# A change to a kernel

A Trainium2 kernel in Tile. Each change is traced through the code before it is run; then its result is given, and at the end why.

## The inputs

The reference program's inputs, by name, type and shape:

~~~text
x: float32 [2708, 128]
adj: float32 [2708, 2708]
L0_gnn_W: float32 [128, 128]
L0_gnn_b: float32 [128]
L1_gnn_W: float32 [128, 128]
L1_gnn_a: float32 [1, 256]
L2_gnn_weight: float32 [128, 128]
L2_gnn_bias: float32 [128]
L3_gnn_node_weight: float32 [256, 128]
L3_gnn_node_bias: float32 [128]
L3_gnn_edge_weight: float32 [128, 128]
L3_gnn_edge_bias: float32 [128]
~~~

## The kernel

This version passes the check below. Parts that the changes do not touch are left out, as marked.

~~~python
from contextlib import ExitStack
import concourse.bass as bass
import concourse.tile as tile
from concourse import mybir
from concourse.masks import make_identity
from concourse._compat import with_exitstack
F32 = mybir.dt.float32
BF16 = mybir.dt.bfloat16
I32 = mybir.dt.int32
AF = mybir.ActivationFunctionType
ALU = mybir.AluOpType
AX = mybir.AxisListType
N = 2708
F = 128
P = 128
NT = (N + P - 1) // P
# ... lines 17 to 23 stand in the diff
NFE = NF + 1
CAP = 126
DSTEP = CAP // SB
GM = 26
BIG = 3.0e38
RC_MAX = 10.0
MAXNORM = 1.0 - 0.004
MIN_NORM = 1e-15
MIN_NORM2 = 1e-30
LN_EPS = 1e-5
def rows(t):
    return min(P, N - t * P)
def width(b):
    return min(BW, N - b * BW)
def tiles(b):
    return range(b * (BW // P), min(NT, (b + 1) * (BW // P)))
@with_exitstack
def kernel_body(
    ctx: ExitStack,
    tc: tile.TileContext,
    xT: bass.AP,
# ... lines 45 to 57 left out
):
    nc = tc.nc
    const = ctx.enter_context(tc.tile_pool(name="const", bufs=1))
    res_pool = ctx.enter_context(tc.tile_pool(name="res", bufs=1))
    big = ctx.enter_context(tc.tile_pool(name="big", bufs=1))
    blk = ctx.enter_context(tc.tile_pool(name="blk", bufs=2))
    col = ctx.enter_context(tc.tile_pool(name="col", bufs=1))
    psum = ctx.enter_context(tc.tile_pool(name="psum", bufs=1, space=bass.MemoryType.PSUM))
    ident = const.tile([P, P], F32, tag="ident", name="ident")
    make_identity(nc, ident)
    ones = const.tile([P, P], F32, tag="ones", name="ones")
# ... lines 69 to 92 left out
    unit0 = iota("unit0", 2, 0, -1, 1)
    nc.gpsimd.tensor_scalar(unit0, unit0, 0.0, None, op0=ALU.is_equal)
# ... lines 95 to 115 left out
    w2T_s = load_const(w2T, [P, F], "w2T_s")
    b2_s = load_const(b2.partition_broadcast(P), [P, F], "b2_s")
    w3_s = const.tile([P, 3 * F], F32, tag="w3_s", name="w3_s")
# ... lines 119 to 121 left out
    b3n_s = load_const(b3n.partition_broadcast(P), [P, F], "b3n_s")
    b3e_s = load_const(b3e.partition_broadcast(P), [P, F], "b3e_s")
    def acc_tile(b, name):
        return psum.tile([P, BW], F32, tag=f"acc{b}", name=name)
    def ps_tile(name):
        return psum.tile([P, BW], F32, tag="ps", name=name, bufs=2)
    def big_tile(tag, name, node_major=True, bufs=1):
        shape = [P, NT, F] if node_major else [P, NP]
        return big.tile(shape, F32, tag=tag, name=name, bufs=bufs)
    def bslice(b):
        return slice(b * BW, b * BW + width(b))
    resident = {}
    def stream_pool():
        return tc.tile_pool(name="stream", bufs=3)
    def a_row(pool, k):
        if k in resident:
            return resident[k]
        if k < RES:
            t = res_pool.tile([P, N], F32, tag=f"res{k}", name=f"res{k}")
            resident[k] = t
        else:
            t = pool.tile([P, N], F32, tag="as", name=f"as{k}")
        nc.sync.dma_start(out=t[: rows(k), :], in_=adjT[k * P : k * P + rows(k), :])
        return t
    def column_sums(dst, sq, b, w_col):
        for t in tiles(b):
            o = t * P - b * BW
            nc.tensor.matmul(dst[:, t : t + 1], lhsT=sq[:, o : o + P], rhs=w_col, start=True, stop=True)
    def square_block(src, b, name):
        sq = blk.tile([P, BW], F32, tag="sq", name=name)
        w = width(b)
        if w % P:
            nc.gpsimd.memset(sq[:, w : len(tiles(b)) * P], 0.0)
        nc.scalar.activation(sq[:, :w], src, AF.Square)
        return sq
    def bcast_block(src, b, name):
        ps = ps_tile(name)
        for t in tiles(b):
            o = t * P - b * BW
            nc.tensor.transpose(ps[:, o : o + P], src[:, t : t + 1].to_broadcast([P, P]), ident)
        return ps
    def node_major_products(rhs, n, evict):
        per = BW // n
        for t0 in range(0, NT, per):
            m = min(per, NT - t0)
            ps = ps_tile(f"nm{t0}")
            for u in range(m):
                nc.tensor.matmul(
                    ps[:, u * n : (u + 1) * n],
                    lhsT=x[:, (t0 + u) * P : (t0 + u + 1) * P],
                    rhs=rhs,
                    start=True,
                    stop=True,
                )
            evict(t0, m, ps[:, : m * n].rearrange("p (u n) -> p u n", n=n))
    def layernorm(s, emit=None):
        st = acc_tile(0, "ln_st")
        for b in range(NB):
            w, cs = width(b), bslice(b)
            pm = ps_tile(f"mean{b}")
            nc.tensor.matmul(pm[:, :w], lhsT=mean_w, rhs=s[:, cs], start=True, stop=True)
            nc.vector.tensor_sub(s[:, cs], s[:, cs], pm[:, :w])
            sq = square_block(s[:, cs], b, f"lnsq{b}")
            column_sums(st, sq, b, mean_w[:, 0:1])
        rstd = col.tile([P, NT], F32, tag="rstd", name="rstd")
        root = nc.scalar.activation(rstd, st[:, :NT], AF.Sqrt, bias=eps_c)
        nc.vector.reciprocal(rstd, rstd)
        for b in range(NB):
            w, cs = width(b), bslice(b)
            pr = bcast_block(rstd, b, f"lnr{b}")
            nc.vector.tensor_mul(x[:, cs], s[:, cs], pr[:, :w])
            if emit is not None:
                emit(cs)
        return root
    def c_tile(name, n=NT):
        return col.tile([P, n], F32, tag=name, name=name)
    def clipped_norm(name, src, n=NT):
        t = c_tile(name, n)
        nc.vector.tensor_scalar(t, src, MIN_NORM2, None, op0=ALU.max)
        nc.scalar.activation(t, t, AF.Sqrt)
        return t
    def proj_scale(name, norm, n=NT):
        t = c_tile(name, n)
        nc.vector.tensor_scalar(t, norm, MAXNORM, None, op0=ALU.max)
        nc.vector.reciprocal(t, t)
        nc.vector.tensor_scalar(t, t, MAXNORM, None, op0=ALU.mult)
        return t
    def artanh(name, z0):
# ... lines 210 to 215 left out
        nc.scalar.activation(lg, lg, AF.Ln)
        w = c_tile(name + "w")
        nc.vector.tensor_mul(w, z, z)
        ser = c_tile(name + "s")
        nc.vector.tensor_scalar(ser, w, 1.0 / 19.0, None, op0=ALU.mult)
        for d in (17, 15, 13, 11, 9, 7, 5, 3):
            nc.vector.scalar_tensor_tensor(ser, ser, 1.0 / d, w, op0=ALU.add, op1=ALU.mult)
        nc.vector.scalar_tensor_tensor(ser, ser, 1.0, z, op0=ALU.add, op1=ALU.mult)
        nc.vector.scalar_tensor_tensor(ser, z, 0.3, ser, op0=ALU.is_lt, op1=ALU.mult)
        nc.vector.tensor_scalar(w, z, 0.3, 0.5, op0=ALU.is_ge, op1=ALU.mult)
        nc.vector.tensor_mul(lg, lg, w)
        nc.vector.tensor_add(ser, ser, lg)
        return ser
    def divided(name, a, b, n=NT):
        t = c_tile(name, n)
        nc.vector.reciprocal(t, b)
        nc.vector.tensor_mul(t, a, t)
        return t
    def multiplied(name, a, b, n=NT):
        t = c_tile(name, n)
        nc.vector.tensor_mul(t, a, b)
# ... lines 237 to 243 stand in the diff
            slices, uacc = {}, {}
            def leaky_exp(t):
                nc.vector.scalar_tensor_tensor(t, t, 0.01, t, op0=ALU.mult, op1=ALU.max)
                nc.scalar.activation(t, t, AF.Exp)
            def prepare(i):
                b, j = steps[i]
                w, jw = width(b), rows(j)
                if j == 0:
                    pr = ps_tile(f"rb{b}")
                    nc.tensor.matmul(
                        pr[:, :w], lhsT=w_row.to_broadcast([P, P]), rhs=x[:, bslice(b)], start=True, stop=True
                    )
                    rb[b] = lp.tile([P, BW], F32, tag="rb", name=f"rb{b}")
                    nc.scalar.copy(rb[b][:, :w], pr[:, :w])
                pc = ps_tile(f"pc{i}")
                nc.tensor.matmul(
                    pc[:, :jw], lhsT=w_col.to_broadcast([P, P]), rhs=x[:, j * P : j * P + jw], start=True, stop=True
                )
                d = lp.tile([P, NT, P], F32, tag="den", name=f"den{i}")
                for k in range(NT):
                    nc.scalar.activation(d[:, k, :jw], pc[:, :jw], AF.Identity, bias=rc[:, k, 1:2])
                leaky_exp(d[:, :, :jw])
                den[i] = d
                dt = lp.tile([P, BW], F32, tag="den_t", name=f"den_t{i}")
# ... lines 268 to 270 left out
            def numerator(i):
# ... lines 272 to 274 left out
                num = acc_tile(i % 4, f"num{i}")
# ... lines 276 to 281 left out
                            slices[k] = slp.tile([P, BW], F32, tag="sl", name=f"sl{b}_{k}")
# ... lines 283 to 288 left out
                att = lp.tile([P, BW], F32, tag="att", name=f"att{i}")
                inv = lp.tile([P, BW], F32, tag="inv", name=f"inv{i}")
# ... lines 291 to 298 left out
            def aggregate(i, att):
                b, j = steps[i]
                w, jw = width(b), rows(j)
                if j == 0:
                    uacc[b] = acc_tile(4 + b % 2, f"uacc{b}")
                nc.tensor.matmul(
                    uacc[b][:, :w], lhsT=xw[:jw, j, :], rhs=att[:jw, :w], start=(j == 0), stop=(j == NT - 1)
                )
                if j == NT - 1:
                    ut = lp.tile([P, BW], F32, tag="ut", name=f"ut{b}", bufs=1)
                    nc.vector.tensor_copy(ut[:, :w], uacc.pop(b)[:, :w])
                    pu = ps_tile(f"pu{b}")
                    for t in tiles(b):
                        o, kw = t * P - b * BW, rows(t)
                        nc.tensor.transpose(pu[:kw, o : o + P], ut[:, o : o + kw], ident)
                        nc.vector.tensor_copy(u_sb[:kw, t, :], pu[:kw, o : o + P])
            prepare(0)
            pending = None
            for i in range(len(steps)):
                if i + 1 < len(steps):
                    prepare(i + 1)
                att = numerator(i)
                if pending is not None:
# ... lines 322 to 327 stand in the diff
            at = a_row(sp, k)
            kw = rows(k)
            for b in range(NB):
                nc.tensor.matmul(
                    deg[b][0:1, : width(b)],
                    lhsT=ones[:kw, 0:1],
                    rhs=at[:kw, bslice(b)],
                    start=(k == 0),
                    stop=(k == NT - 1),
                )
            below = blk.tile([P, N], BF16, tag="below", name=f"below{k}", bufs=1)
            nc.scalar.activation(
                below[:kw, :], at[:kw, :], AF.Relu, scale=-1.0, accum_out=neg_sum[:kw, k : k + 1]
            )
        deg_row = big_tile("z1", "deg_row", node_major=False)
        nc.gpsimd.memset(deg_row[0:1, N:], 1.0)
        dps = ps_tile("dps")
        for b in range(NB):
            nc.vector.tensor_copy(deg_row[0:1, bslice(b)], deg[b][0:1, : width(b)])
            for t in tiles(b):
# ... lines 348 to 364 left out
        z = big_tile("z0", "z_l0")
# ... lines 366 to 370 left out
        acc = [acc_tile(b, f"a0_{b}") for b in range(NB)]
        for k in range(NT):
            at = a_row(sp, k)
            kw = rows(k)
            for b in range(NB):
                nc.tensor.matmul(
# ... lines 377 to 381 left out
                    skip_group_check=True,
                )
        for b in range(NB):
            for t in tiles(b):
                o, kw = t * P - b * BW, rows(t)
                nc.tensor.matmul(
# ... lines 388 to 392 left out
                    skip_group_check=True,
                )
        d_all = big_tile("z1", "d_all", node_major=False)
        s = big_tile("z2", "s0", node_major=False)
        for b in range(NB):
            w, cs = width(b), bslice(b)
# ... lines 399 to 408 left out
    w_col = w1ext[:, F : F + 1]
    w_row = w1ext[:, F + 1 : F + 2]
    xw = big_tile("z0", "xw")
    rc = col.tile([P, NT, 2], F32, tag="rc", name="rc")
    def evict_xw(t0, m, ps):
        nc.vector.tensor_copy(xw[:, t0 : t0 + m, :], ps[:, :, :F])
        nc.scalar.copy(rc[:, t0 : t0 + m, :], ps[:, :, F : F + 2])
    node_major_products(w1ext, F + 2, evict_xw)
    xw_d = tc.dram_tile([NP, F], F32, name="xw_d")
    nc.sync.dma_start(out=xw_d.rearrange("(t p) f -> p t f", p=P), in_=xw)
    r_c = c_tile("r_c")
    c_c = c_tile("c_c")
    for t, i in ((c_c, 0), (r_c, 1)):
        nc.vector.tensor_scalar(t, rc[:, :, i], RC_MAX, -RC_MAX, op0=ALU.min, op1=ALU.max)
    e1 = c_tile("e1")
    e2 = c_tile("e2")
    gj = c_tile("gj")
    nc.scalar.activation(e1, r_c, AF.Exp)
    nc.scalar.activation(e2, r_c, AF.Exp, scale=0.01)
    nc.scalar.activation(gj, c_c, AF.Exp, scale=0.99)
    negc = c_tile("negc")
# ... lines 430 to 451 stand in the diff
            rank_ps = ps_tile("rank_ps")
            for t in range(NT):
                kw = rows(t)
                o = t * P
                cm = srt([P, NP], f"cm{t}", BF16, 2, "cm")
                dg = srt([P, P], f"dgc{t}", BF16, 2, "dgc")
                rk = r_c[:kw, t : t + 1]
                nc.gpsimd.memset(cm[:kw, N:], 0.0)
                if t:
                    nc.vector.tensor_scalar(cm[:kw, :o], r_b[:kw, :o], rk, None, op0=ALU.is_gt)
                if o + P < N:
                    nc.vector.tensor_scalar(
                        cm[:kw, o + P : N], r_b[:kw, o + P : N], rk, None, op0=ALU.is_ge
                    )
                nc.vector.scalar_tensor_tensor(
                    dg[:kw, :kw], r_b[:kw, o : o + kw], rk, upper[:kw, :kw], op0=ALU.is_ge, op1=ALU.mult
                )
                nc.vector.scalar_tensor_tensor(
                    cm[:kw, o : o + kw], r_b[:kw, o : o + kw], rk, dg[:kw, :kw], op0=ALU.is_gt, op1=ALU.max
                )
                for s in range(NT):
                    nc.tensor.matmul(
# ... lines 474 to 478 left out
                        skip_group_check=True,
# ... lines 480 to 574 left out
            pos = srt(grid, "pos")
# ... lines 576 to 604 left out
            jps = ps_tile("jps")
            for dst, sl, val in ((kps, qk, vk), (jps, mj, vj)):
                for t in range(NT):
                    oh = srt([P, P], f"ohs{t}", F32, 3, "ohs")
                    nc.vector.tensor_scalar(oh, iota_0, sl[:, t : t + 1], None, op0=ALU.is_equal)
                    nc.tensor.matmul(
                        dst[:, : 3 * GM],
# ... lines 612 to 614 left out
                        stop=(t == NT - 1),
                    )
            nc.vector.tensor_copy(ks, kps[:, : 3 * GM].rearrange("p (g n) -> p g n", n=3))
            nc.vector.tensor_copy(js, jps[:, : 3 * GM].rearrange("p (g n) -> p g n", n=3))
            for h in range(2):
                fi = srt([P, GM], f"fi{h}", F32, 2, "fi")
                nc.vector.tensor_scalar(fi, ks[:, :, 0], float(h), 0.0, op0=ALU.add, op1=ALU.max)
                nc.vector.tensor_scalar(row_i[:, h, :], fi, float(2 * N - 1), None, op0=ALU.min)
            fj_i = srt([P, GM], "fj_i")
            nc.vector.tensor_scalar(fj_i, js[:, :, 0], float(N), 0.0, op0=ALU.add, op1=ALU.max)
# ... lines 625 to 648 stand in the diff
                at = a_row(sp, k)
                kw = rows(k)
                for b in range(NB):
                    o = 32 * (b % 4)
                    nc.tensor.matmul(
                        tot[b][o : o + 1, : width(b)],
                        lhsT=e1[:kw, k : k + 1],
                        rhs=at[:kw, bslice(b)],
                        start=(k == 0),
                        stop=(k == NT - 1),
                    )
# ... lines 660 to 908 stand in the diff
    import concourse.tile as _tile
    from concourse import mybir as _mybir
    from concourse.bass_utils import run_bass_kernel_spmd as _run
    a = {name: _np.asarray(v) for name, v in inputs.items()}
    laid = {
        "xT": a["x"].T,
        "adjT": a["adj"].T,
        "w0T": a["L0_gnn_W"].T,
        "b0": a["L0_gnn_b"].reshape(F, 1),
        "w1": a["L1_gnn_W"],
        "w1T": a["L1_gnn_W"].T,
        "a1": a["L1_gnn_a"].reshape(2, F).T,
# ... lines 921 to 929 left out
    for name, v in laid.items():
        v = _np.ascontiguousarray(v)
        arrays[f"in_{name}_dram"] = v
        args.append(nc.dram_tensor(f"in_{name}_dram", v.shape, _mybir.dt.from_np(v.dtype), kind="ExternalInput").ap())
    args.append(nc.dram_tensor("out_0_dram", (F, N), _mybir.dt.float32, kind="ExternalOutput").ap())
# ... lines 935 to 938 left out
~~~

## The check

Each version is built for the chip and then run in the instruction-level simulator with its race detector on. The run must end, and the outputs must be finite and agree with the reference within bounds. A version can fail by a data race, a semaphore race, a deadlock, NaN or inf, wrong values, a read of memory that it has not written, or a refusal by the build. The simulator fills memory that was never written with NaN and refuses most reads of bytes that still belong to an earlier tile. Tile gives a tile its slot at its first write; tiles of one tag take their slots in the order in which the code first writes them, while other ready work may be reordered; a deadlock over slots is found when the kernel is built. The race detector takes semaphore waits and drains, with what follows from them, as order. Queue order serves between TensorE's matmuls and transposes, except in the row-tile case below; on another engine it does not order a compute instruction's write after an earlier compute instruction's read, whatever the distance. It also counts as data races, when nothing orders them, two engines on one PSUM bank and 32-partition quadrant, reads included; two matmuls from different row tiles of one tiling mode into one bank and quadrant; and two Pool instructions in which different Q7 cores both read or both write the same 16 partitions, the cores being counted from each operand's start partition. A wait on an engine's compute instruction covers its earlier compute instructions. Most reads of SBUF or PSUM bytes last written under another tensor's name are refused, padding included.

## Change 1, to the kernel above

~~~diff
--- before.py
+++ after.py
@@ -17,7 +17,7 @@
 NP = NT * P
 BW = 512
 NB = (N + BW - 1) // BW
-RES = 4
+RES = 3
 HALF = N // 2
 SB = 18
 NF = (N + SB - 1) // SB
@@ -237,7 +237,7 @@
         return t
     def dense_attention(u_sb, xw_d, rc, w_row, w_col):
         with tc.tile_pool(name="l1", bufs=2) as lp, tc.tile_pool(name="slices", bufs=NT - RES) as slp:
-            xw = lp.tile([P, NT, F], F32, tag="xw", name="xw_again", bufs=1)
+            xw = big_tile("z1", "xw_again")
             nc.sync.dma_start(out=xw, in_=xw_d.rearrange("(t p) f -> p t f", p=P))
             steps = [(b, j) for b in range(NB) for j in range(NT)]
             den, den_t, rb = {}, {}, {}
@@ -322,6 +322,189 @@
                     aggregate(*pending)
                 pending = (i, att)
             aggregate(*pending)
+    def rest_of_net(u_sb, signed):
+        with stream_pool() as sp, tc.tile_pool(name="l3", bufs=1) as l3:
+            acc = [acc_tile(b, f"a1_{b}") for b in range(NB)]
+            for k in range(NT):
+                at = a_row(sp, k)
+                kw = rows(k)
+                for b in range(NB):
+                    nc.tensor.matmul(
+                        acc[b][:, : width(b)],
+                        lhsT=u_sb[:kw, k, :],
+                        rhs=at[:kw, bslice(b)],
+                        start=(k == 0),
+                        stop=(k == NT - 1),
+                    )
+            s = big_tile("z1", "s1", node_major=False)
+            for b in range(NB):
+                cs = bslice(b)
+                nc.vector.tensor_add(s[:, cs], acc[b][:, : width(b)], x[:, cs])
+            layernorm(s)
+            st = acc_tile(0, "xn_st")
+            for b in range(NB):
+                sq = square_block(x[:, bslice(b)], b, f"xsq{b}")
+                column_sums(st, sq, b, ones[:, 0:1])
+            xn = clipped_norm("xn", st[:, :NT])
+            mx = big_tile("z0", "mx")
+            tmp = big_tile("z2", "l2_tmp")
+            def evict_mx(t0, m, ps):
+                nc.vector.tensor_copy(mx[:, t0 : t0 + m, :], ps)
+                nc.scalar.activation(tmp[:, t0 : t0 + m, :], ps, AF.Square)
+            node_major_products(w2T_s, F, evict_mx)
+            y = const.tile([P, F], F32, tag="y", name="y")
+            ysq = const.tile([P, F], F32, tag="ysq", name="ysq")
+            y2 = c_tile("y2", 1)
+            nc.vector.tensor_mul(ysq, b2_s, b2_s)
+            nc.vector.tensor_reduce(y2, ysq, AX.X, ALU.add)
+            bn = clipped_norm("bn", y2, 1)
+            bt = c_tile("bt", 1)
+            nc.scalar.activation(bt, bn, AF.Tanh)
+            bs = multiplied("bs", divided("bq", bt, bn, 1), proj_scale("bp", bt, 1), 1)
+            nc.vector.tensor_scalar(y, b2_s, bs, None, op0=ALU.mult)
+            nc.vector.tensor_mul(ysq, y, y)
+            nc.vector.tensor_reduce(y2, ysq, AX.X, ALU.add)
+            mx2 = c_tile("mx2")
+            nc.vector.tensor_reduce(mx2, tmp, AX.X, ALU.add)
+            mxy = c_tile("mxy")
+            nc.vector.tensor_mul(tmp, mx, y.unsqueeze(1).to_broadcast([P, NT, F]))
+            nc.vector.tensor_reduce(mxy, tmp, AX.X, ALU.add)
+            mxn = clipped_norm("mxn", mx2)
+            arg = multiplied("arg", divided("ratio", mxn, xn), artanh("at", xn))
+            th = c_tile("th")
+            nc.scalar.activation(th, arg, AF.Tanh)
+            pj = proj_scale("pj", th)
+            alpha = multiplied("alpha", divided("tq", th, mxn), pj)
+            rn = multiplied("rn", th, pj)
+            x2 = multiplied("x2", rn, rn)
+            xy1 = multiplied("xy1", mxy, alpha)
+            nc.vector.tensor_scalar(xy1, xy1, 2.0, 1.0, op0=ALU.mult, op1=ALU.add)
+            dn = c_tile("dn")
+            nc.vector.scalar_tensor_tensor(dn, x2, y2, xy1, op0=ALU.mult, op1=ALU.add)
+            nc.vector.tensor_scalar(dn, dn, MIN_NORM, None, op0=ALU.max)
+            nc.vector.reciprocal(dn, dn)
+            ca = c_tile("ca")
+            nc.vector.scalar_tensor_tensor(ca, xy1, y2, alpha, op0=ALU.add, op1=ALU.mult)
+            nc.vector.tensor_mul(ca, ca, dn)
+            cb = c_tile("cb")
+            nc.vector.tensor_scalar(cb, x2, -1.0, 1.0, op0=ALU.mult, op1=ALU.add)
+            nc.vector.tensor_mul(cb, cb, dn)
+            h = big_tile("z1", "h")
+            for t in range(NT):
+                nc.scalar.activation(h[:, t, :], mx[:, t, :], AF.Copy, scale=ca[:, t : t + 1])
+                nc.vector.scalar_tensor_tensor(
+                    h[:, t, :], y, cb[:, t : t + 1], h[:, t, :], op0=ALU.mult, op1=ALU.add
+                )
+            h2 = c_tile("h2")
+            nc.scalar.activation(tmp, h, AF.Square)
+            nc.vector.tensor_reduce(h2, tmp, AX.X, ALU.add)
+            hn = clipped_norm("hn", h2)
+            hp = proj_scale("hp", hn)
+            pn = multiplied("pn", hn, hp)
+            nc.vector.tensor_scalar(pn, pn, MIN_NORM, None, op0=ALU.max)
+            fac = multiplied("fac", divided("lq", artanh("at", pn), pn), hp)
+            nc.vector.tensor_mul(h, h, fac.unsqueeze(2).to_broadcast([P, NT, F]))
+            acc = [acc_tile(b, f"a2_{b}") for b in range(NB)]
+            for k in range(NT):
+                at = a_row(sp, k)
+                kw = rows(k)
+                for b in range(NB):
+                    nc.tensor.matmul(
+                        acc[b][:, : width(b)],
+                        lhsT=h[:kw, k, :],
+                        rhs=at[:kw, bslice(b)],
+                        start=(k == 0),
+                        stop=(k == NT - 1),
+                    )
+            s = big_tile("z2", "s2", node_major=False)
+            su = ps_tile("su")
+            for b in range(NB):
+                w, cs = width(b), bslice(b)
+                sq = square_block(acc[b][:, :w], b, f"usq{b}")
+                column_sums(su, sq, b, ones[:, 0:1])
+                nc.vector.tensor_scalar(s[:, cs], acc[b][:, :w], 0.0, None, op0=ALU.max)
+                sq = square_block(s[:, cs], b, f"rsq{b}")
+                column_sums(su[:, NT : 2 * NT], sq, b, ones[:, 0:1])
+            un = clipped_norm("un", su[:, :NT])
+            vr = clipped_norm("vr", su[:, NT : 2 * NT])
+            ut_ = c_tile("utanh")
+            nc.scalar.activation(ut_, un, AF.Tanh)
+            up = proj_scale("up", ut_)
+            upn = multiplied("upn", ut_, up)
+            nc.vector.tensor_scalar(upn, upn, MIN_NORM, None, op0=ALU.max)
+            c1 = multiplied("c1", divided("uq", ut_, un), up)
+            nc.vector.tensor_mul(c1, c1, divided("ul", artanh("at", upn), upn))
+            vn = multiplied("vn", c1, vr)
+            nc.vector.tensor_scalar(vn, vn, MIN_NORM, None, op0=ALU.max)
+            vt = c_tile("vt")
+            nc.scalar.activation(vt, vn, AF.Tanh)
+            g = multiplied("g", divided("vq", vt, vn), proj_scale("vp", vt))
+            nc.vector.tensor_mul(g, g, c1)
+            for b in range(NB):
+                w, cs = width(b), bslice(b)
+                pg = bcast_block(g, b, f"pg{b}")
+                nc.vector.tensor_mul(s[:, cs], s[:, cs], pg[:, :w])
+                nc.vector.tensor_add(s[:, cs], s[:, cs], x[:, cs])
+            layernorm(s)
+            n_mask = 2 if signed else 1
+            edge = big_tile("z2", "edge")
+            nd = [l3.tile([P, NT, 3, F], BF16, tag=f"nd{n}", name=f"nd{n}") for n in range(n_mask)]
+            def evict_p(t0, m, ps):
+                nc.vector.tensor_copy(edge[:, t0 : t0 + m, :], ps[:, :, 2 * F :])
+                for n in range(n_mask):
+                    rest = blk.tile([P, F], F32, tag="rest", name=f"rest{t0}_{n}", bufs=3)
+                    for u in range(m):
+                        part = ps[:, u, n * F : (n + 1) * F]
+                        dst = nd[n][:, t0 + u]
+                        nc.scalar.copy(dst[:, 0, :], part)
+                        nc.vector.tensor_sub(rest, part, dst[:, 0, :])
+                        nc.scalar.copy(dst[:, 1, :], rest)
+                        nc.vector.tensor_sub(dst[:, 2, :], rest, dst[:, 1, :])
+            node_major_products(w3_s, 3 * F, evict_p)
+            bsum = const.tile([P, F], F32, tag="bsum", name="bsum")
+            nc.vector.tensor_add(bsum, b3n_s, b3e_s)
+            acc = [acc_tile(b, f"a3_{b}") for b in range(NB)]
+            for k in range(NT):
+                at = a_row(sp, k)
+                kw = rows(k)
+                masks = []
+                for n in range(n_mask):
+                    m = l3.tile([P, N], BF16, tag=f"mask{n}", name=f"mask{n}_{k}", bufs=3 - n_mask)
+                    op = ALU.is_lt if n else ALU.is_gt
+                    nc.vector.tensor_scalar(m[:kw, :], at[:kw, :], 0.0, None, op0=op)
+                    masks.append(m)
+                dg = blk.tile([P, P], F32, tag="dg", name=f"dg{k}")
+                nc.vector.tensor_mul(dg[:kw, :kw], at[:kw, k * P : k * P + kw], ident[:kw, :kw])
+                steps = [(edge[:kw, k, :], at)]
+                for n in range(n_mask):
+                    steps += [(nd[n][:kw, k, i, :], masks[n]) for i in range(3)]
+                for i, (w3k, m) in enumerate(steps):
+                    for b in range(NB):
+                        nc.tensor.matmul(
+                            acc[b][:, : width(b)],
+                            lhsT=w3k,
+                            rhs=m[:kw, bslice(b)],
+                            start=(k == 0 and i == 0),
+                            stop=(k == NT - 1 and i == len(steps) - 1 and b < NB - 1),
+                            skip_group_check=True,
+                        )
+                b = k * P // BW
+                o = k * P - b * BW
+                nc.tensor.matmul(
+                    acc[b][:, o : o + kw],
+                    lhsT=bsum[:kw, :],
+                    rhs=dg[:kw, :kw],
+                    start=False,
+                    stop=(k == NT - 1),
+                    skip_group_check=True,
+                )
+            s = big_tile("z0", "s3", node_major=False)
+            for b in range(NB):
+                cs = bslice(b)
+                nc.vector.scalar_tensor_tensor(
+                    s[:, cs], x[:, cs], 2.0, acc[b][:, : width(b)], op0=ALU.mult, op1=ALU.add
+                )
+            layernorm(s, emit=lambda cs: nc.sync.dma_start(out=outT[:, cs], in_=x[:, cs]))
     with stream_pool() as sp:
         deg = [acc_tile(b, f"deg{b}") for b in range(NB)]
         for k in range(NT):
@@ -430,22 +613,20 @@
     nc.vector.tensor_scalar(negc, c_c, -1.0, None, op0=ALU.mult)
     nc.vector.tensor_add(negc, negc, pad_big)
     r_b = big_tile("z2", "r_b", node_major=False)
-    q_b = big_tile("z1", "q_b", node_major=False)
-    for b in range(NB):
-        w, cs = width(b), bslice(b)
-        pr = bcast_block(r_c, b, f"rb{b}")
-        nc.vector.tensor_copy(r_b[:, cs], pr[:, :w])
-        nc.scalar.activation(q_b[:, cs], pr[:, :w], AF.Exp, scale=0.99)
     flag_i = col.tile([1, 1], I32, tag="flag_i", name="flag_i")
     with tc.tile_pool(name="grp", bufs=1) as gp:
-        w_all = gp.tile([P, GM, P], F32, tag="w_all", name="w_all")
-        xw_g = gp.tile([P, GM, F], F32, tag="xw_g", name="xw_g")
+        q_b = gp.tile([P, NP], F32, tag="q_b", name="q_b")
         suf0 = gp.tile([1, N], F32, tag="suf0", name="suf0")
         ks = gp.tile([P, GM, 3], F32, tag="ks", name="ks")
         js = gp.tile([P, GM, 3], F32, tag="js", name="js")
         inval = gp.tile([P, GM], F32, tag="inval", name="inval")
         row_i = gp.tile([P, 2, GM], I32, tag="row_i", name="row_i")
         xw_i = gp.tile([P, GM], I32, tag="xw_i", name="xw_i")
+        for b in range(NB):
+            w, cs = width(b), bslice(b)
+            pr = bcast_block(r_c, b, f"rb{b}")
+            nc.vector.tensor_copy(r_b[:, cs], pr[:, :w])
+            nc.scalar.activation(q_b[:, cs], pr[:, :w], AF.Exp, scale=0.99)
         with tc.tile_pool(name="sort", bufs=1) as st_p:
             def srt(shape, name, dt=F32, bufs=1, tag=None):
                 return st_p.tile(shape, dt, tag=tag or name, name=name, bufs=bufs)
@@ -625,24 +806,6 @@
             nc.vector.tensor_scalar(xw_i, fj_i, float(N), None, op0=ALU.min)
             nc.vector.tensor_scalar(inval, js[:, :, 2], -1.0, 1.0, op0=ALU.mult, op1=ALU.add)
             nc.vector.tensor_scalar(inval, inval, 1.0e-18, None, op0=ALU.max)
-            sc = srt([P, GM], "sc")
-            nc.vector.tensor_scalar(sc, ks[:, :, 1], -1.0, unit0[:, 0:1], op0=ALU.mult, op1=ALU.add)
-            bi = srt([P, GM], "bi")
-            nc.vector.tensor_scalar(bi, ks[:, :, 2], unit0[:, 1:2], None, op0=ALU.add)
-            nc.vector.tensor_copy(w_all[:, :, 0], sc)
-            nc.vector.tensor_copy(w_all[:, :, 1], bi)
-            for g in range(GM):
-                pg = ps_tile(f"gb{g}")
-                nc.tensor.transpose(pg[:, :P], js[:, g, 1:2].to_broadcast([P, P]), ident)
-                nc.scalar.activation(
-                    w_all[:, g, 2:], pg[:, 2:P], AF.Relu, scale=sc[:, g : g + 1], bias=bi[:, g : g + 1]
-                )
-                nc.gpsimd.indirect_dma_start(
-                    out=xw_g[:, g, :],
-                    out_offset=None,
-                    in_=xw_d,
-                    in_offset=bass.IndirectOffsetOnAxis(ap=xw_i[:, g : g + 1], axis=0),
-                )
         with tc.tile_pool(name="stream1", bufs=3) as sp:
             tot = [acc_tile(b, f"t1_{b}") for b in range(NB)]
             for k in range(NT):
@@ -660,249 +823,107 @@
             for b in range(NB):
                 o = 32 * (b % 4)
                 nc.vector.tensor_copy(suf0[0:1, bslice(b)], tot[b][o : o + 1, : width(b)])
-        adj_h = adjT.rearrange("k (h w) -> (k h) w", h=2)
-        chunks = [(0, BW), (BW, 2 * BW), (2 * BW, HALF)]
-        with tc.tile_pool(name="main", bufs=1) as mp:
-            ut = big_tile("z0", "ut", node_major=False)
-            nc.gpsimd.memset(ut[:, N:], 0.0)
-            for h in range(2):
-                h0 = h * HALF
-                uacc = [acc_tile(c, f"uacc{h}_{c}") for c in range(3)]
-                gat = {}
-                num_tags = [("acc3", 1), ("acc4", 1), ("acc5", 1), ("ps", 2), ("ps", 2)]
-                def gather(g):
-                    gat[g] = mp.tile([P, HALF], F32, tag="gat", name=f"gat{h}_{g}", bufs=4)
+        def grouped_attention(u_sb):
+            adj_h = adjT.rearrange("k (h w) -> (k h) w", h=2)
+            chunks = [(0, BW), (BW, 2 * BW), (2 * BW, HALF)]
+            with tc.tile_pool(name="main", bufs=1) as mp:
+                w_all = mp.tile([P, GM, P], F32, tag="w_all", name="w_all")
+                xw_g = mp.tile([P, GM, F], F32, tag="xw_g", name="xw_g")
+                sc = mp.tile([P, GM], F32, tag="sc", name="sc")
+                nc.vector.tensor_scalar(sc, ks[:, :, 1], -1.0, unit0[:, 0:1], op0=ALU.mult, op1=ALU.add)
+                bi = mp.tile([P, GM], F32, tag="bi", name="bi")
+                nc.vector.tensor_scalar(bi, ks[:, :, 2], unit0[:, 1:2], None, op0=ALU.add)
+                nc.vector.tensor_copy(w_all[:, :, 0], sc)
+                nc.vector.tensor_copy(w_all[:, :, 1], bi)
+                for g in range(GM):
+                    pg = ps_tile(f"gb{g}")
+                    nc.tensor.transpose(pg[:, :P], js[:, g, 1:2].to_broadcast([P, P]), ident)
+                    nc.scalar.activation(
+                        w_all[:, g, 2:], pg[:, 2:P], AF.Relu, scale=sc[:, g : g + 1], bias=bi[:, g : g + 1]
+                    )
                     nc.gpsimd.indirect_dma_start(
-                        out=gat[g],
+                        out=xw_g[:, g, :],
                         out_offset=None,
-                        in_=adj_h,
-                        in_offset=bass.IndirectOffsetOnAxis(ap=row_i[:, h, g : g + 1], axis=0),
+                        in_=xw_d,
+                        in_offset=bass.IndirectOffsetOnAxis(ap=xw_i[:, g : g + 1], axis=0),
                     )
-                def aggregate(g, att):
+                ut = big_tile("z0", "ut", node_major=False)
+                nc.gpsimd.memset(ut[:, N:], 0.0)
+                for h in range(2):
+                    h0 = h * HALF
+                    uacc = [acc_tile(c, f"uacc{h}_{c}") for c in range(3)]
+                    gat = {}
+                    num_tags = [("acc3", 1), ("acc4", 1), ("acc5", 1), ("ps", 2), ("ps", 2)]
+                    def gather(g):
+                        gat[g] = mp.tile([P, HALF], F32, tag="gat", name=f"gat{h}_{g}", bufs=4)
+                        nc.gpsimd.indirect_dma_start(
+                            out=gat[g],
+                            out_offset=None,
+                            in_=adj_h,
+                            in_offset=bass.IndirectOffsetOnAxis(ap=row_i[:, h, g : g + 1], axis=0),
+                        )
+                    def aggregate(g, att):
+                        for c, (ca, cb) in enumerate(chunks):
+                            nc.tensor.matmul(
+                                uacc[c][:, : cb - ca],
+                                lhsT=xw_g[:, g, :],
+                                rhs=att[:, ca:cb],
+                                start=(g == 0),
+                                stop=(g == GM - 1),
+                            )
+                    for g in range(3):
+                        gather(g)
+                    nc.vector.memset(gat[0][0:2, :], 0.0)
+                    nc.vector.tensor_copy(gat[0][0:1, :], suf0[0:1, h0 : h0 + HALF])
+                    pending = None
+                    for g in range(GM):
+                        if g + 3 < GM:
+                            gather(g + 3)
+                        ln_n = mp.tile([P, HALF], F32, tag="ln_n", name=f"ln{h}_{g}", bufs=2)
+                        att = mp.tile([P, HALF], F32, tag="att", name=f"att{h}_{g}", bufs=3)
+                        nc.vector.tensor_scalar(
+                            att, q_b[:, h0 : h0 + HALF], js[:, g, 1:2], 1.0, op0=ALU.mult, op1=ALU.max
+                        )
+                        for c, (ca, cb) in enumerate(chunks):
+                            tag, nb = num_tags[(3 * g + c) % 5]
+                            num = psum.tile([P, BW], F32, tag=tag, name=f"num{h}_{g}_{c}", bufs=nb)
+                            nc.tensor.matmul(
+                                num[:, : cb - ca], lhsT=w_all[:, g, :], rhs=gat[g][:, ca:cb], start=True, stop=True
+                            )
+                            if g + 1 < GM:
+                                nc.vector.tensor_copy(gat[g + 1][0:2, ca:cb], num[0:2, : cb - ca])
+                            nc.scalar.activation(
+                                ln_n[:, ca:cb],
+                                num[:, : cb - ca],
+                                AF.Ln,
+                                scale=js[:, g, 2:3],
+                                bias=inval[:, g : g + 1],
+                            )
+                        nc.scalar.activation(ln_n, ln_n, AF.Exp, scale=-1.0)
+                        nc.vector.tensor_mul(att, att, ln_n)
+                        if pending is not None:
+                            aggregate(*pending)
+                        pending = (g, att)
+                    aggregate(*pending)
                     for c, (ca, cb) in enumerate(chunks):
-                        nc.tensor.matmul(
-                            uacc[c][:, : cb - ca],
-                            lhsT=xw_g[:, g, :],
-                            rhs=att[:, ca:cb],
-                            start=(g == 0),
-                            stop=(g == GM - 1),
+                        nc.vector.tensor_copy(ut[:, h0 + ca : h0 + cb], uacc[c][:, : cb - ca])
+                for b in range(NB):
+                    pu = ps_tile(f"pu{b}")
+                    for t in tiles(b):
+                        o, kw = t * P - b * BW, rows(t)
+                        nc.tensor.transpose(pu[:, o : o + P], ut[:, t * P : (t + 1) * P], ident)
+                        nc.vector.tensor_scalar(
+                            u_sb[:kw, t, :], pu[:kw, o : o + P], e2[:kw, t : t + 1], None, op0=ALU.mult
                         )
-                for g in range(3):
-                    gather(g)
-                nc.vector.memset(gat[0][0:2, :], 0.0)
-                nc.vector.tensor_copy(gat[0][0:1, :], suf0[0:1, h0 : h0 + HALF])
-                pending = None
-                for g in range(GM):
-                    if g + 3 < GM:
-                        gather(g + 3)
-                    ln_n = mp.tile([P, HALF], F32, tag="ln_n", name=f"ln{h}_{g}", bufs=2)
-                    att = mp.tile([P, HALF], F32, tag="att", name=f"att{h}_{g}", bufs=3)
-                    nc.vector.tensor_scalar(
-                        att, q_b[:, h0 : h0 + HALF], js[:, g, 1:2], 1.0, op0=ALU.mult, op1=ALU.max
-                    )
-                    for c, (ca, cb) in enumerate(chunks):
-                        tag, nb = num_tags[(3 * g + c) % 5]
-                        num = psum.tile([P, BW], F32, tag=tag, name=f"num{h}_{g}_{c}", bufs=nb)
-                        nc.tensor.matmul(
-                            num[:, : cb - ca], lhsT=w_all[:, g, :], rhs=gat[g][:, ca:cb], start=True, stop=True
-                        )
-                        if g + 1 < GM:
-                            nc.vector.tensor_copy(gat[g + 1][0:2, ca:cb], num[0:2, : cb - ca])
-                        nc.scalar.activation(
-                            ln_n[:, ca:cb],
-                            num[:, : cb - ca],
-                            AF.Ln,
-                            scale=js[:, g, 2:3],
-                            bias=inval[:, g : g + 1],
-                        )
-                    nc.scalar.activation(ln_n, ln_n, AF.Exp, scale=-1.0)
-                    nc.vector.tensor_mul(att, att, ln_n)
-                    if pending is not None:
-                        aggregate(*pending)
-                    pending = (g, att)
-                aggregate(*pending)
-                for c, (ca, cb) in enumerate(chunks):
-                    nc.vector.tensor_copy(ut[:, h0 + ca : h0 + cb], uacc[c][:, : cb - ca])
+        flag = nc.values_load(flag_i, min_val=0, max_val=1)
+        with tc.If(flag > 0) as cmp:
+            u_sb = big_tile("z2", "u_any")
+            dense_attention(u_sb, xw_d, rc, w_row, w_col)
+            rest_of_net(u_sb, True)
+        with cmp.Else():
             u_sb = big_tile("z2", "u_sb")
-            for b in range(NB):
-                pu = ps_tile(f"pu{b}")
-                for t in tiles(b):
-                    o, kw = t * P - b * BW, rows(t)
-                    nc.tensor.transpose(pu[:, o : o + P], ut[:, t * P : (t + 1) * P], ident)
-                    nc.vector.tensor_scalar(
-                        u_sb[:kw, t, :], pu[:kw, o : o + P], e2[:kw, t : t + 1], None, op0=ALU.mult
-                    )
-    flag = nc.values_load(flag_i, min_val=0, max_val=1)
-    with tc.If(flag > 0):
-        dense_attention(u_sb, xw_d, rc, w_row, w_col)
-    with stream_pool() as sp:
-        acc = [acc_tile(b, f"a1_{b}") for b in range(NB)]
-        for k in range(NT):
-            at = a_row(sp, k)
-            kw = rows(k)
-            for b in range(NB):
-                nc.tensor.matmul(
-                    acc[b][:, : width(b)],
-                    lhsT=u_sb[:kw, k, :],
-                    rhs=at[:kw, bslice(b)],
-                    start=(k == 0),
-                    stop=(k == NT - 1),
-                )
-        s = big_tile("z1", "s1", node_major=False)
-        for b in range(NB):
-            cs = bslice(b)
-            nc.vector.tensor_add(s[:, cs], acc[b][:, : width(b)], x[:, cs])
-        layernorm(s)
-        st = acc_tile(0, "xn_st")
-        for b in range(NB):
-            sq = square_block(x[:, bslice(b)], b, f"xsq{b}")
-            column_sums(st, sq, b, ones[:, 0:1])
-        xn = clipped_norm("xn", st[:, :NT])
-        mx = big_tile("z0", "mx")
-        tmp = big_tile("z2", "l2_tmp")
-        def evict_mx(t0, m, ps):
-            nc.vector.tensor_copy(mx[:, t0 : t0 + m, :], ps)
-            nc.scalar.activation(tmp[:, t0 : t0 + m, :], ps, AF.Square)
-        node_major_products(w2T_s, F, evict_mx)
-        y = const.tile([P, F], F32, tag="y", name="y")
-        ysq = const.tile([P, F], F32, tag="ysq", name="ysq")
-        y2 = c_tile("y2", 1)
-        nc.vector.tensor_mul(ysq, b2_s, b2_s)
-        nc.vector.tensor_reduce(y2, ysq, AX.X, ALU.add)
-        bn = clipped_norm("bn", y2, 1)
-        bt = c_tile("bt", 1)
-        nc.scalar.activation(bt, bn, AF.Tanh)
-        bs = multiplied("bs", divided("bq", bt, bn, 1), proj_scale("bp", bt, 1), 1)
-        nc.vector.tensor_scalar(y, b2_s, bs, None, op0=ALU.mult)
-        nc.vector.tensor_mul(ysq, y, y)
-        nc.vector.tensor_reduce(y2, ysq, AX.X, ALU.add)
-        mx2 = c_tile("mx2")
-        nc.vector.tensor_reduce(mx2, tmp, AX.X, ALU.add)
-        mxy = c_tile("mxy")
-        nc.vector.tensor_mul(tmp, mx, y.unsqueeze(1).to_broadcast([P, NT, F]))
-        nc.vector.tensor_reduce(mxy, tmp, AX.X, ALU.add)
-        mxn = clipped_norm("mxn", mx2)
-        arg = multiplied("arg", divided("ratio", mxn, xn), artanh("at", xn))
-        th = c_tile("th")
-        nc.scalar.activation(th, arg, AF.Tanh)
-        pj = proj_scale("pj", th)
-        alpha = multiplied("alpha", divided("tq", th, mxn), pj)
-        rn = multiplied("rn", th, pj)
-        x2 = multiplied("x2", rn, rn)
-        xy1 = multiplied("xy1", mxy, alpha)
-        nc.vector.tensor_scalar(xy1, xy1, 2.0, 1.0, op0=ALU.mult, op1=ALU.add)
-        dn = c_tile("dn")
-        nc.vector.scalar_tensor_tensor(dn, x2, y2, xy1, op0=ALU.mult, op1=ALU.add)
-        nc.vector.tensor_scalar(dn, dn, MIN_NORM, None, op0=ALU.max)
-        nc.vector.reciprocal(dn, dn)
-        ca = c_tile("ca")
-        nc.vector.scalar_tensor_tensor(ca, xy1, y2, alpha, op0=ALU.add, op1=ALU.mult)
-        nc.vector.tensor_mul(ca, ca, dn)
-        cb = c_tile("cb")
-        nc.vector.tensor_scalar(cb, x2, -1.0, 1.0, op0=ALU.mult, op1=ALU.add)
-        nc.vector.tensor_mul(cb, cb, dn)
-        h = big_tile("z1", "h")
-        for t in range(NT):
-            nc.scalar.activation(h[:, t, :], mx[:, t, :], AF.Copy, scale=ca[:, t : t + 1])
-            nc.vector.scalar_tensor_tensor(
-                h[:, t, :], y, cb[:, t : t + 1], h[:, t, :], op0=ALU.mult, op1=ALU.add
-            )
-        h2 = c_tile("h2")
-        nc.scalar.activation(tmp, h, AF.Square)
-        nc.vector.tensor_reduce(h2, tmp, AX.X, ALU.add)
-        hn = clipped_norm("hn", h2)
-        hp = proj_scale("hp", hn)
-        pn = multiplied("pn", hn, hp)
-        nc.vector.tensor_scalar(pn, pn, MIN_NORM, None, op0=ALU.max)
-        fac = multiplied("fac", divided("lq", artanh("at", pn), pn), hp)
-        nc.vector.tensor_mul(h, h, fac.unsqueeze(2).to_broadcast([P, NT, F]))
-        acc = [acc_tile(b, f"a2_{b}") for b in range(NB)]
-        for k in range(NT):
-            at = a_row(sp, k)
-            kw = rows(k)
-            for b in range(NB):
-                nc.tensor.matmul(
-                    acc[b][:, : width(b)],
-                    lhsT=h[:kw, k, :],
-                    rhs=at[:kw, bslice(b)],
-                    start=(k == 0),
-                    stop=(k == NT - 1),
-                )
-        s = big_tile("z2", "s2", node_major=False)
-        su = ps_tile("su")
-        for b in range(NB):
-            w, cs = width(b), bslice(b)
-            sq = square_block(acc[b][:, :w], b, f"usq{b}")
-            column_sums(su, sq, b, ones[:, 0:1])
-            nc.vector.tensor_scalar(s[:, cs], acc[b][:, :w], 0.0, None, op0=ALU.max)
-            sq = square_block(s[:, cs], b, f"rsq{b}")
-            column_sums(su[:, NT : 2 * NT], sq, b, ones[:, 0:1])
-        un = clipped_norm("un", su[:, :NT])
-        vr = clipped_norm("vr", su[:, NT : 2 * NT])
-        ut_ = c_tile("utanh")
-        nc.scalar.activation(ut_, un, AF.Tanh)
-        up = proj_scale("up", ut_)
-        upn = multiplied("upn", ut_, up)
-        nc.vector.tensor_scalar(upn, upn, MIN_NORM, None, op0=ALU.max)
-        c1 = multiplied("c1", divided("uq", ut_, un), up)
-        nc.vector.tensor_mul(c1, c1, divided("ul", artanh("at", upn), upn))
-        vn = multiplied("vn", c1, vr)
-        nc.vector.tensor_scalar(vn, vn, MIN_NORM, None, op0=ALU.max)
-        vt = c_tile("vt")
-        nc.scalar.activation(vt, vn, AF.Tanh)
-        g = multiplied("g", divided("vq", vt, vn), proj_scale("vp", vt))
-        nc.vector.tensor_mul(g, g, c1)
-        for b in range(NB):
-            w, cs = width(b), bslice(b)
-            pg = bcast_block(g, b, f"pg{b}")
-            nc.vector.tensor_mul(s[:, cs], s[:, cs], pg[:, :w])
-            nc.vector.tensor_add(s[:, cs], s[:, cs], x[:, cs])
-        layernorm(s)
-        prods = [big_tile(tag, f"prod{n}") for n, tag in enumerate(("z0", "z1", "z2"))]
-        def evict_p(t0, m, ps):
-            for n, eng in enumerate((nc.vector.tensor_copy, nc.scalar.copy, nc.vector.tensor_copy)):
-                eng(prods[n][:, t0 : t0 + m, :], ps[:, :, n * F : (n + 1) * F])
-        node_major_products(w3_s, 3 * F, evict_p)
-        bsum = const.tile([P, F], F32, tag="bsum", name="bsum")
-        nc.vector.tensor_add(bsum, b3n_s, b3e_s)
-        with tc.tile_pool(name="l3", bufs=2) as mp:
-            acc = [acc_tile(b, f"a3_{b}") for b in range(NB)]
-            for k in range(NT):
-                at = a_row(sp, k)
-                kw = rows(k)
-                pos = mp.tile([P, N], F32, tag="pos", name=f"pos{k}")
-                neg = mp.tile([P, N], F32, tag="neg", name=f"neg{k}")
-                dg = mp.tile([P, P], F32, tag="dg", name=f"dg{k}")
-                nc.vector.tensor_scalar(pos[:kw, :], at[:kw, :], 0.0, None, op0=ALU.is_gt)
-                nc.vector.tensor_scalar(neg[:kw, :], at[:kw, :], 0.0, None, op0=ALU.is_lt)
-                nc.vector.tensor_mul(dg[:kw, :kw], at[:kw, k * P : k * P + kw], ident[:kw, :kw])
-                for n, m in ((2, at), (0, pos), (1, neg)):
-                    for b in range(NB):
-                        nc.tensor.matmul(
-                            acc[b][:, : width(b)],
-                            lhsT=prods[n][:kw, k, :],
-                            rhs=m[:kw, bslice(b)],
-                            start=(k == 0 and n == 2),
-                            stop=(k == NT - 1 and n == 1 and b < NB - 1),
-                            skip_group_check=True,
-                        )
-                b = k * P // BW
-                o = k * P - b * BW
-                nc.tensor.matmul(
-                    acc[b][:, o : o + kw],
-                    lhsT=bsum[:kw, :],
-                    rhs=dg[:kw, :kw],
-                    start=False,
-                    stop=(k == NT - 1),
-                    skip_group_check=True,
-                )
-            s = mp.tile([P, N], F32, tag="pos", name="s3")
-            for b in range(NB):
-                cs = bslice(b)
-                nc.vector.scalar_tensor_tensor(
-                    s[:, cs], x[:, cs], 2.0, acc[b][:, : width(b)], op0=ALU.mult, op1=ALU.add
-                )
-            layernorm(s, emit=lambda cs: nc.sync.dma_start(out=outT[:, cs], in_=x[:, cs]))
+            grouped_attention(u_sb)
+            rest_of_net(u_sb, False)
 def kernel(**inputs):
     import numpy as _np
     import concourse.bacc as _bacc
~~~

### Trace

1. The hunks in the diff's order.
- `RES = 3`: `res3` goes, and row 3 streams through tag `as`.
- `dense_attention`: `xw_again` moves from pool `l1` to big tag `z1`. The slices pool gets `NT - RES` = 19 slots.
- `rest_of_net` is new. It holds the old tail, with `edge` in z2, bf16 `nd0`/`nd1`, bf16 masks, `rest` and `dg` in `blk`, and `s3` in z0.
- `q_b` moves from z1 to pool `grp`, and its fill moves after the tile.
- `w_all`, `xw_g`, `sc` and `bi` move to pool `main`, inside `grouped_attention`.
- `flag` is loaded inside `grp`. `If` runs dense plus rest with `True`; `Else` runs grouped plus rest with `False`.

2. Resident rows. Does a branch return a row loaded only in the other branch? The degree pass runs k = 0..21 before the branch and fills `resident` for 0, 1, 2. Both branches find those entries and read loaded tiles. Row 3 takes `t = pool.tile(... tag="as")` and gets its own DMA at each call. No row depends on the other branch.

3. `xw_again` in z1. Who holds z1? `d_all` from layer 0 was last there, since `q_b` has left. In the dense branch the order of first writes is xw_again, s1, h. Its last reader is `lhsT=xw[:jw, j, :]` in the last aggregate, before s1's add. Shape [128,22,128] fp32 equals the old one, and the whole of `xw_d` is written by the earlier DMA from `xw`. Closed.

4. z2 and z0. `r_b` (z2) is read in the sort only; then u_any or u_sb, l2_tmp, s2, edge. u_sb's reader is the a1 loop, before `tmp` is written. s2's last reader is `tensor_mul(x, s, pr)` in layernorm, and edge is written after that from PSUM. z0 goes ut, mx, s3; mx's last read is the copy into `h`. No tile is read after its successor in its tag is first written, and none written before the `If` is read inside it, so there is no slot cycle.

5. Are the moved PSUM users within eight banks? acc0..acc5 plus ps with two slots make eight. In grouped, uacc takes 0..2 and num takes acc3, acc4, acc5, ps, ps. The `gb` transposes use ps before the first num, and each is read by one activation. In dense, numerators use acc0..3 and uacc acc4/5. The a3 accumulators take acc0..5 with ps released by then. The split's readers on Scalar and Vector share a bank, but each vector subtract needs the scalar's `dst`, and Tile orders same-bank pairs.

6. `evict_p` by hand. per = 512 // 384 = 1, so t0 = 0..21, m = 1, ps is [128,1,384]. At t0 = 0, n = 0: `dst = nd[0][:, 0]` is [128,3,128], `part` is columns 0:128. Piece 0 = bf16(part), rest = part - piece 0, piece 1 = bf16(rest), piece 2 = rest - piece 1. For n = 1 columns are 128:256; edge gets 256:384. t0 = 11 and t0 = 21 differ only in index. Every operand has at most one PSUM input, and PSUM is only read. Three bf16 pieces carry about 24 bits, and masks are exactly 0 or 1, so the values survive.

7. The a3 loop. With n_mask = 1, steps are edge/at, then three nd0 pieces: four per k. Start is true only at k = 0, i = 0, where each bank is written over its full width; all later matmuls add. For k = 21, kw = 20: `m[:20, bslice(b)]` reads rows written by the compare on `[:kw]`. b = 5, o = 2688 - 2560 = 128; the diagonal matmul writes 128:148 of width(5) = 148. It carries the stop. Both fp32 operands pair with fp32, and bf16 with bf16. With n_mask = 2 there are seven steps and one slot per mask tag; matmuls of row k must finish before row k+1's compare, a wait with no cycle.

8. Does dropping the negative part in Else change the result? If some entry is negative, the result needs the flag to be set. `neg_sum` is gathered in the degree pass; the lines forming `flag_i` are left out. On nonnegative adjacency the omitted term is zero, whichever branch runs.

9. `q_b` and the weights. The fill writes `q_b[:, cs]` for columns 0:2708 under the new name; grouped reads h0 = 0 and 1354, each 1354 wide, so it ends at 2708. `w_all[:, :, 0]`, `[:, :, 1]` and `[:, g, 2:]` cover all 128 columns before g = 0. `xw_g[:, g, :]` gets one gather per g, from indices in `xw_i`, now in the live `grp` pool. `ks`, `js` and `inval` are in grp too and outlive the sort pool.

10. Space, as differences. Before, persistent was res 43,328; now 32,496. blk grows by rest 1,536 and dg 1,024. Grouped: grp+main was 38,496 + 48,744, now 23,136 + 75,576, so net growth is 11,472 - 10,832 + 2,560 = 3,200.
Dense: l1 loses xw 11,264, slices grow 2,048, grp adds 23,136, res loses 10,832, blk adds 2,560: growth 5,648.

11. Is dense near the limit? Printed tiles: four [P,NP]-size big tiles (taking x as one) 45,056; res 32,496; blk 4,096 + 5,416 + 2,560 = 12,072; grp 23,136; l1: den 22,528, den_t, rb, att, inv 16,384, ut 2,048; slices 38,912. Sum 192,632. The Trainium skill's SBUF page gives about 208 KiB usable, leaving about 20,200 for const and col. Const is near 12.3 KB and col near 5.0 KB, under 3 KB spare. An exact sum cannot be formed because const lines are left out.

12. The signed tail: stream 32,496 + nd 33,792 + masks 10,832 = 77,120, against dense's 79,872. It is smaller. The unsigned tail is 60,224. The sort pool has more room than before.

13. Names and branches. Tags such as `y`, `bsum` and `acc0` are allocated in both branches; the first use's readers precede the second's writes in the trace. Flag is read before both branches, and nothing after the branches reads a tile from only one of them. Output is written by `layernorm(... emit=...)` in each, once per run.

14. Weighing. The riskiest new access is the matmul on `nd[n][:kw, k, i, :]` with the bf16 mask; it is closed by the three writes to `dst` and `[:kw, :]` in the compare. The remaining exposure is SBUF space in the dense branch and Tile's handling of slots across Else. No printed line shows a fault, so the forecast is a pass.

Verdict before the run: it passes the check (chance of passing: 72 in 100).

### Result

The version passed the check.

## Why change 1 passed

A near version deadlocked:

~~~text
DeadlockException: Deadlock detected!
Tile xw_again_2182 (needed by I-2183, InstDMACopy from kernel.py::241) is waiting for a slot of tag 'z1' of pool 'big' (bufs=1); all of that tag's slots are held by q_b_856.
Tile dg2_12057 (needed by I-12058, InstTensorTensor from kernel.py::477) is waiting for a slot of tag 'dg' of pool 'blk' (bufs=2); all of that tag's slots are held by dg0_11959, dg1_12008.
[cut]
~~~

From that version to this one:

~~~diff
--- before.py
+++ after.py
@@ -18,5 +18,5 @@
 BW = 512
 NB = (N + BW - 1) // BW
-RES = 4
+RES = 3
 HALF = N // 2
 SB = 18
@@ -614,12 +614,7 @@
     nc.vector.tensor_add(negc, negc, pad_big)
     r_b = big_tile("z2", "r_b", node_major=False)
-    q_b = big_tile("z1", "q_b", node_major=False)
-    for b in range(NB):
-        w, cs = width(b), bslice(b)
-        pr = bcast_block(r_c, b, f"rb{b}")
-        nc.vector.tensor_copy(r_b[:, cs], pr[:, :w])
-        nc.scalar.activation(q_b[:, cs], pr[:, :w], AF.Exp, scale=0.99)
     flag_i = col.tile([1, 1], I32, tag="flag_i", name="flag_i")
     with tc.tile_pool(name="grp", bufs=1) as gp:
+        q_b = gp.tile([P, NP], F32, tag="q_b", name="q_b")
         suf0 = gp.tile([1, N], F32, tag="suf0", name="suf0")
         ks = gp.tile([P, GM, 3], F32, tag="ks", name="ks")
@@ -628,4 +623,9 @@
         row_i = gp.tile([P, 2, GM], I32, tag="row_i", name="row_i")
         xw_i = gp.tile([P, GM], I32, tag="xw_i", name="xw_i")
+        for b in range(NB):
+            w, cs = width(b), bslice(b)
+            pr = bcast_block(r_c, b, f"rb{b}")
+            nc.vector.tensor_copy(r_b[:, cs], pr[:, :w])
+            nc.scalar.activation(q_b[:, cs], pr[:, :w], AF.Exp, scale=0.99)
         with tc.tile_pool(name="sort", bufs=1) as st_p:
             def srt(shape, name, dt=F32, bufs=1, tag=None):
~~~

The place most likely to break was big tag `z1`, which has one slot. `xw_again = big_tile("z1", "xw_again")` is first written by a DMA inside `with tc.If(flag > 0)`, while `q_b`'s last reader, `att, q_b[:, h0 : h0 + HALF], ...`, now sits in `grouped_attention` under `cmp.Else()`. The `If` with its `Else` is scheduled as one unit, and a tile written before it and used inside keeps its slot until it ends. A `q_b` in `z1` would therefore have to live until `Else`, yet free its slot inside `If`.

The near version kept `q_b = big_tile("z1", "q_b", node_major=False)`. Its message names exactly that pair: `xw_again_2182`, needed by I-2183, waits for `z1`, held by `q_b_856`. The passing version uses `q_b = gp.tile([P, NP], F32, tag="q_b", name="q_b")` and fills it after that line. `z1` then passes to `xw_again` with no reader left in `Else`, and pool `grp` stays open over both branches.

The `dg2_12057` line is likely a consequence: tag `dg` of `blk` with two slots stands unchanged in the passing version.

The deciding rule is that a slot is freed only after all of its tile's accessors. It is Tile's rule for releases, and the message together with the code's branches bears it out. The deadlock arose in the build, so no program reached a chip.

The trace in hindsight. The forecast was right. Step 3 decided it: it asked who holds `z1` and answered "since `q_b` has left", but never said that the old holder's reader lies in `Else`, after the waiting write in `If`. Step 4's slot-order test holds for `z0` and `z2`, where no tile written before the `If` is read inside it. The recounts agree: growth 3,200 and 5,648 bytes, dense sum 192,632 with about 20,200 left, tails 77,120 and 60,224. The const and col totals in step 11 and the flag in step 8 rested on left-out lines. The pass settles that the pools fit and that slots carry across `Else`. It does not show which branches ran, so the values of an unexercised branch are not run.

To carry over. When work moves into `If` and `Else` bodies, list for every single-slot tag the tile live at entry and its last reader. If that reader is in `Else` while `If` first writes another tile of the tag, the build deadlocks.
